# A change to a kernel

A Trainium2 kernel in raw Bass. Each change is traced through the code before it is run; then its result is given, and at the end why.

## The inputs

From the reference program:

~~~python
kernel_name = 'mk_vit_tower_cls_d1_tok_img256_0c0ded'
~~~

The reference program's inputs, by name, type and shape:

~~~text
x: float32 [16, 256, 56, 56]
cls_tok: float32 [1, 1, 256]
L0_tok_w1: float32 [768, 256]
L0_tok_b1: float32 [768]
L0_tok_w2: float32 [256, 256]
L0_tok_b2: float32 [256]
L0_tok_pos_emb: float32 [7, 7]
L0_attn_t: float32 [4]
L0_attn_w_qkv: float32 [256, 384]
L0_attn_mem_kv: float32 [2, 4, 32, 4]
L0_attn_w_out: float32 [128, 256]
L0_attn_b_out: float32 [256]
L0_attn_g_out: float32 [256]
L0_attn_g_pre: float32 [256]
L0_ffn_attention_mask: float32 [8, 1, 1, 4096]
L0_ffn_wr: float32 [256, 1]
L0_ffn_br: float32 [1]
L0_ffn_w1: float32 [256, 1024]
L0_ffn_b1: float32 [1024]
L0_ffn_w2: float32 [1024, 256]
L0_ffn_b2: float32 [256]
~~~

## The kernel

This version passes the check below. Parts that the changes do not touch are left out, as marked.

~~~python
from contextlib import ExitStack
import concourse.bass as bass
from concourse import mybir
from concourse.bass import ds
ALU = mybir.AluOpType
ACT = mybir.ActivationFunctionType
F32 = mybir.dt.float32
BF16 = mybir.dt.bfloat16
FP16 = mybir.dt.float16
I32 = mybir.dt.int32
AX = mybir.AxisListType.X
NB, C, HT, WD = 16, 256, 56, 56
WS, NH, E = 4, 8, 32
NWR = HT // WS
STEP = WS * WD
NTOK = HT * WD + 1
BLK = 32
NJ = STEP // BLK
TT = STEP // 2
KC = C // 128
NS = NB * NWR
HID, NMEM = 128, 4
# ... lines 23 to 26 left out
NSEL = NB * KK
NPAIR = (NSEL + 255) // 256
SLOTS = NPAIR * 2
SEG = 400
LASTROW = NTOK - 7 * SEG
EPS = 1e-5
# ... lines 33 to 35 left out
QSC = float(E ** -0.5)
OUTLAG = 4 + NWR
RING = 20
CR = 4
def link(eng, ins, sem, value):
    ins.then_inc(sem, 1)
    eng.wait_ge(sem, value)
def pool_waits(nc, dot, n):
    nc.gpsimd.tensor_tensor(dot[:, n:n + 1], dot[:, 0:1], dot[:, 0:1], ALU.add)
# ... lines 45 to 74 stand in the diff
    out, x2d, wd, clsd = A["out"], A["x2d"], A["wd"], A["clsd"]
    with ExitStack() as ctx:
        def sb(name, shape, dt=F32):
            return ctx.enter_context(nc.sbuf_tensor(name, shape, dt))
        bank = [ctx.enter_context(nc.psum_tensor(f"bank{n}", [128, 512], F32)) for n in range(8)]
        P_QV, P_K, P_SC, P_PV, P_W2, P_T, P_LIN, P_LK = bank
        w1T = sb("w1T", [128, KC, 6, 128]); b1c = sb("b1c", [128, 6])
        w2T = sb("w2T", [128, KC, C]); b2r = sb("b2r", [128, C])
        tbl = sb("tbl", [128, 2, STEP]); posr = sb("posr", [128, STEP])
        ident = sb("ident", [128, 128])
# ... lines 85 to 93 stand in the diff
        smx = sb("smx", [128, 2 * NJ]); ssm = sb("ssm", [128, 2 * NJ]); srec = sb("srec", [128, 2 * NJ])
        pT = sb("pT", [128, 2, 2 * NJ, BLK])
# ... lines 96 to 98 left out
        mhalf = sb("mhalf", [TT, 4])
# ... lines 100 to 102 left out
        qraw = sb("qraw", [TT, 8, 32]); qmx = sb("qmx", [TT, 8]); qsh = sb("qsh", [TT, 8, 32])
        qex = sb("qex", [TT, 8, 32]); qsm = sb("qsm", [TT, 8]); qrc = sb("qrc", [TT, 8]); qs = sb("qs", [TT, 8, 32])
# ... lines 105 to 111 stand in the diff
        h2 = sb("h2", [TT, 2, C]); bst2 = sb("bst2", [TT, 2, 6]); mv2 = sb("mv2", [TT, 2, 2]); r2 = sb("r2", [TT, 2])
        x2 = sb("x2", [TT, 2, 2, C]); bs = sb("bs", [TT, 2, 2, C]); wj = sb("wj", [TT, 2, C])
        ws0 = sb("ws0", [TT, 2]); wsv = sb("wsv", [TT, 2, 2])
        clsq = sb("clsq", [128, 1]); clso = sb("clso", [1, 2, C]); pdot = sb("pdot", [1, 8]); vdot = sb("vdot", [1, 4])
# ... lines 116 to 127 stand in the diff
        x_ld, st_d = (S["x_ld0"], S["x_ld1"]), (S["st_d0"], S["st_d1"])
        def stored(eng, e, s):
            eng.wait_ge(st_d[e], (s - e) * 24 + 48)
        def credit(eng, who):
            for n in steps[who]:
                eng.sem_inc(S[n], CR)
# ... lines 134 to 161 left out
        def group(ap):
            return ap[:].rearrange("p (g o) -> p g o", o=1).broadcast_to([ap.shape[0], ap.shape[1], 32])
# ... lines 164 to 186 left out
        with nc.Block() as block:
            @block.sync
            def _(sp):
                for dst, name in loads:
                    sp.dma_start(dst[:], A[name]).then_inc(S["w_ld"], 16)
                sp.dma_start(kcst[:, 1:1 + NMEM], A["memk"]).then_inc(S["w_ld"], 16)
                sp.dma_start(vst[1:1 + NMEM, 2 * NWR, :], A["memv"]).then_inc(S["w_ld"], 16)
                sp.dma_start(wd, A["wpad"]).then_inc(S["w_ld"], 16)
                sp.wait_ge(S["w_ld"], W_ALL)
            @block.vector
            def _(dve):
                dve.wait_ge(S["w_ld"], W_ALL)
                n = [0]
                def lnk(ins, k=None):
# ... lines 201 to 208 stand in the diff
                    lnk(nc.vector.tensor_copy(hh[:, 0, t, :], clsr[:]))
                layer_norm_1(hh[:, 0], 0, lnk, lambda name: (S["ini"], 1), lambda: dve.wait_ge(S["set_g"], 5),
# ... lines 211 to 213 left out
                dve.wait_ge(S["set_p"], 1)
                nc.vector.tensor_copy(xnT[:].rearrange("p k t -> p (k t)"), P_T[:, 0:KC * STEP]).then_inc(S["ini"], 1)
                dve.wait_ge(S["set_p"], 2)
# ... lines 217 to 225 left out
                nc.vector.tensor_tensor(qs[:], qex[:], group(qrc), ALU.mult).then_inc(S["ini"], 1)
                dve.wait_ge(S["set_p"], 3)
# ... lines 228 to 230 left out
            def _(act):
                act.wait_ge(S["ini"], 5)
                nc.scalar.activation(qex[:], qsh[:], ACT.Exp).then_inc(S["set_a"], 1)
                credit(act, "scalar")
# ... lines 235 to 240 stand in the diff
                lin_qv(pe)
                lin_k(pe).then_inc(S["set_p"], 1)
                pe.wait_ge(S["ini"], 6)
                transpose_q(pe).then_inc(S["set_p"], 1)
# ... lines 245 to 247 left out
            def _(pool):
                nc.gpsimd.memset(qblk[:], 0.0).then_inc(S["set_g"], 1)
                nc.gpsimd.memset(vblk[:], 0.0).then_inc(S["set_g"], 1)
                nc.gpsimd.memset(pdot[:], 0.0).then_inc(S["set_g"], 1)
                nc.gpsimd.memset(mhalf[:], -0.5).then_inc(S["set_g"], 1)
                pool.wait_ge(S["set_g"], 4)
                pool.wait_ge(S["ini"], 1)
                nc.gpsimd.tensor_tensor(pwo[:], pwi[:], mhalf[:], ALU.pow).then_inc(S["set_g"], 1)
                credit(pool, "gpsimd")
        with nc.Block() as block:
            @block.sync
            def _(sp):
                for e in range(2):
                    sp.sem_inc(st_d[e], 48)
# ... lines 262 to 267 stand in the diff
                            .then_inc(x_ld[1 - e], 16)
# ... lines 269 to 286 stand in the diff
                for e in range(2):
                    sp.wait_ge(st_d[e], 48 + 24 * NS)
                sp.wait_ge(S["cls_st"], 16 * NB)
# ... lines 290 to 354 stand in the diff
                def body(F, b, i, e, on):
                    if "mix" in on:
# ... lines 357 to 359 left out
                        for m in range(2):
                            ins = nc.scalar.activation(
                                oT[:, m, :].rearrange("p (r w c) -> p r w c", r=WS, c=WS),
                                P_PV[:, m * STEP:(m + 1) * STEP].rearrange("p (w r c) -> p r w c", r=WS, c=WS), ACT.Copy)
# ... lines 364 to 385 stand in the diff
                            .then_inc(S["ctx_e"], 1)
                    if "lin" in on:
                        s = F - 3
                        at(act, "tx_ps", s)
# ... lines 390 to 402 stand in the diff
                        for t in range(2):
                            ins = nc.scalar.activation(s1[:, ds(ring(F, 2, 2 * C) + t * C, C)], hh[:, e, t, :],
                                                       ACT.Identity, bias=nmr[:, e, t:t + 1], scale=asc[:, e, t:t + 1])
# ... lines 406 to 415 stand in the diff
                        for g in range(8):
                            act.wait_ge(S["ctx_t"], b * 8 - 8 + g + 1)
                            act.wait_ge(S["ctx_ps"], b * 8 - 8 + g + 1)
                            src = P_LK if g % 2 else P_K
# ... lines 420 to 424 left out
                        nc.scalar.activation(kT[:, NTOK - 1:KCOL], kcst[:], ACT.Copy).then_inc(S["kc_d"], 1)
                    if "lin" in on:
# ... lines 427 to 429 left out
                        nc.scalar.activation(qraw[:].rearrange("p (t g) d -> p t (g d)", t=2), p_lin3[:, :, 0:128],
                                             ACT.Copy).then_inc(S["q_cp"], 1)
                        i3 = i - 3 if not isinstance(i, int) or i >= 3 else i - 3 + NWR
                        nc.scalar.activation(vst[:, ds(i3 * 2, 2), :], p_lin3[:, :, 128:256], ACT.Copy)\
                            .then_inc(S["v_cp"], 1)
                        at(act, "lk_ps", s)
                        nc.scalar.activation(kT[:, ds(i3 * STEP, STEP)], P_LK[:, 0:STEP], ACT.Copy)\
                            .then_inc(S["k_cp"], 1)
                    if "tq" in on:
                        s = F - 4
# ... lines 440 to 450 stand in the diff
                def project(e, f, P, name):
# ... lines 452 to 457 left out
                def body(F, b, i, e, on):
                    if "attn" in on:
# ... lines 460 to 468 left out
                        ins.then_inc(S["sc_ps"], 1)
                    if "mix" in on:
# ... lines 471 to 474 left out
                        for n in range(2 * NJ):
                            ins = nc.tensor.matmul(P_PV[:, n * BLK:(n + 1) * BLK],
                                                   vblk[:, e, n, :, :].rearrange("p h q -> p (h q)"),
                                                   pT[:, e, n, :], start=True, stop=True)
# ... lines 479 to 489 stand in the diff
                        at(pe, "o_t", s)
# ... lines 491 to 496 left out
                    if "lin" in on:
                        s = F - 3
                        at(pe, "xn_d", s)
# ... lines 500 to 513 stand in the diff
                        for t in range(2):
                            ins = nc.tensor.matmul(P_K[0:TT, t * C:(t + 1) * C], qc[:, e, t * TT:(t + 1) * TT], Mw[:],
                                                   start=True, stop=True)
                        ins.then_inc(S["o2_ps"], 1)
                    if "ctx" in on:
                        pe.wait_ge(S["ctx_e"], b)
# ... lines 520 to 526 stand in the diff
                            if g >= 2:
                                pe.wait_ge(S["ctx_n"], b * 8 - 8 + g - 1)
                            P = P_LK if g % 2 else P_K
                            if g < 7:
                                for q in range(4):
                                    c0 = (4 * g + q) * TT
                                    ins = nc.tensor.transpose(P[0:TT, q * 128:(q + 1) * 128], kT[:, c0:c0 + TT], ident[:])
                            else:
                                ins = nc.tensor.transpose(P[0:1 + NMEM, 0:128], kT[:, NTOK - 1:KCOL], ident[:])
                            ins.then_inc(S["ctx_t"], 1)
# ... lines 537 to 565 left out
                    if "tq" in on:
# ... lines 567 to 569 left out
                        transpose_q(pe).then_inc(S["tq_ps"], 1)
                schedule(pe, body)
            @block.vector
            def _(dve):
                def body(F, b, i, e, on):
                    if "ctx" in on:
                        at(dve, "k_cp", F - 4)
# ... lines 577 to 583 stand in the diff
                        last_row = isinstance(i, int) and i == 0
# ... lines 585 to 590 left out
                        ins.then_inc(S["sm_a"], 1)
                        at(dve, "sm_a", s)
# ... lines 593 to 598 stand in the diff
                        at(dve, "s1_d", s - 2)
# ... lines 600 to 602 left out
                        ins.then_inc(S["h_a"], 1)
# ... lines 604 to 672 stand in the diff
                        nc.vector.tensor_copy(clso[0:1, 0, :], P_LIN[0:1, 0:C]).then_inc(S["cls_c"], 1)
                    if "lin" in on:
                        s = F - 3
                        at(dve, "q_cp", s)
# ... lines 677 to 687 stand in the diff
            @block.sync
            def _(sp):
                sp.dma_start(ob[0:G, 0, :], clsd).then_inc(S["fin_ld"], 16)
                sp.wait_ge(S["fin_d"], 8)
                sp.dma_start(out[:, 0, :], bs[0:G, 0, 0, :]).then_inc(S["fin_st"], 16)
                sp.dma_start(x2d[:, 0, :], x2[0:G, 0, 0, :]).then_inc(S["fin_st"], 16)
                sp.dma_start(wd[:, 0:1], wsv[0:G, 0, 0:1], allow_slow_non_contiguous=True)\
                    .then_inc(S["fin_st"], 16)
                sp.wait_ge(S["fin_st"], 48)
            @block.gpsimd
            def _(pool):
                pool.wait_ge(S["fin_d"], 2)
                nc.gpsimd.tensor_tensor(ors[0:G, 0:1], onr[0:G, 0:1], mhalf[0:G, 0:1], ALU.pow).then_inc(S["fin_p"], 1)
                pool.wait_ge(S["fin_d"], 7)
                nc.gpsimd.tensor_tensor(r2[0:G, 0:1], v2[0:G, 0:1], mhalf[0:G, 0:1], ALU.pow).then_inc(S["fin_p"], 1)
            @block.scalar
            def _(act):
                act.wait_ge(S["fin_d"], 1)
                nc.scalar.activation(osq[0:G, 0, :], ob[0:G, 1, :], ACT.Square, scale=float(C) ** -0.5,
                                     accum_out=oss[0:G, 0:1]).then_inc(S["fin_a"], 1)
            @block.vector
            def _(dve):
                n = [0]
                def lnk(ins):
# ... lines 712 to 718 stand in the diff
                lnk(nc.vector.scalar_tensor_tensor(out=ou[0:G, 0, :], in0=ob[0:G, 1, :], scalar=ors[0:G, 0:1],
# ... lines 720 to 724 left out
                dve.wait_ge(S["fin_p"], 2)
                nc.vector.tensor_scalar(x2[0:G, 0, 0, :], h2[0:G, 0, :], mv2[0:G, 0, 0:1], r2[0:G, 0:1],
                                        ALU.subtract, ALU.mult).then_inc(S["fin_x"], 1)
# ... lines 728 to 734 left out
def select_program(nc, A, ctx):
    wd = A["wd"]
    def sb(name, shape, dt=F32):
        return ctx.enter_context(nc.sbuf_tensor(name, shape, dt))
    ids = sb("ids", [128, SLOTS], I32)
    with ExitStack() as tmp:
        def tb(name, shape, dt=F32):
            return tmp.enter_context(nc.sbuf_tensor(name, shape, dt))
# ... lines 743 to 757 left out
        S = {n: tmp.enter_context(nc.semaphore("sel_" + n)) for n in "ld c cn cp n r rd pr prd l0 l mm lst".split()}
# ... lines 759 to 761 left out
        with nc.Block() as block:
# ... lines 763 to 771 left out
                def lnk(ins, v):
                    link(dve, ins, S["c"], v)
# ... lines 774 to 827 left out
            def _(pe):
# ... lines 829 to 839 left out
                def add(q, v, start, stop):
# ... lines 841 to 852 left out
def feed_forward_program(nc, A, ids):
    with ExitStack() as ctx:
        def sb(name, shape, dt=F32):
            return ctx.enter_context(nc.sbuf_tensor(name, shape, dt))
# ... lines 857 to 865 left out
        S = {n: ctx.enter_context(nc.semaphore("ff_" + n)) for n in
             "dot ld ix g0 g1 xt xc h0 h1 h2 h3 e y ya ym wc w s0 s1".split()}
# ... lines 868 to 879 left out
        with nc.Block() as block:
# ... lines 881 to 933 left out
            def _(pe):
                def turn(p, e):
                    pe.wait_ge(g[e], (p - e) * 16 + 32)
                    pe.wait_ge(S["xc"], p + 2)
                    for t in range(2):
                        for k in range(KC):
                            ins = nc.tensor.transpose(P_X[:, k * 256 + t * 128:k * 256 + (t + 1) * 128],
                                                      xg[:, e, t, k * 128:(k + 1) * 128], idn[:])
                    ins.then_inc(S["xt"], 1)
                def up(p, e):
                    pe.wait_ge(S["xc"], p + 3)
                    for n in range(4):
                        pe.wait_ge(S["e"], (p + 1) * 4 + n + 1)
                        for m in range(2):
                            for k in range(KC):
                                hb = 2 * n + m
                                ins = nc.tensor.matmul(P_H[n][:, m * 256:(m + 1) * 256], w1[:, k, hb * 128:(hb + 1) * 128],
                                                       xgT[:, e, k, :], start=(k == 0), stop=(k == KC - 1))
                        ins.then_inc(S[f"h{n}"], 1)
                def down(p, e):
                    pe.wait_ge(S["ya"], p + 1)
                    pe.wait_ge(S["e"], (p + 2) * 4 + 4)
                    for t in range(2):
                        for hb in range(NHB):
                            ins = nc.tensor.matmul(P_Y[e][:, t * C:(t + 1) * C], hT[:, e, hb, t * 128:(t + 1) * 128],
                                                   w2[:, hb, :], start=(hb == 0), stop=(hb == NHB - 1))
                    ins.then_inc(S["y"], 1)
# ... lines 961 to 963 left out
                turn(0, 0)
# ... lines 965 to 976 stand in the diff
                act.wait_ge(S["ld"], 16 * len(loads))
                act.sem_inc(S["e"], 8)
                def body(p, e, last):
                    act.wait_ge(S["y"], p + 1)
                    for n in range(4):
                        act.wait_ge(S[f"h{n}"], p + 1)
                        for m in range(2):
                            hb = 2 * n + m
                            ins = nc.scalar.activation(hT[:, e, hb, :], P_H[n][:, m * 256:(m + 1) * 256],
                                                       ACT.Gelu_apprx_tanh, bias=b1[:, hb:hb + 1])
                        ins.then_inc(S["e"], 1)
                pairs(act, body)
            @block.vector
            def _(dve):
                dve.wait_ge(S["ld"], 16 * len(loads))
                dve.sem_inc(S["xc"], 2)
# ... lines 993 to 1002 stand in the diff
                        ins = nc.vector.tensor_tensor_reduce(wsj[:, t, :], xg[:, e, t, :], wr[:], 1.0, 0.0, ALU.mult,
                                                             ALU.add, wg[:, t:t + 1])
                    ins.then_inc(S["w"], 1)
                    dve.wait_ge(S["w"], p + 3)
                    nc.vector.tensor_scalar(wgb[:, e, :], wg[:], br[:, 0:1], None, ALU.add).then_inc(S["wc"], 1)
                def second(p, e, last):
                    dve.wait_ge(S["y"], p + 3)
                    nc.vector.tensor_tensor(yb[:, e], P_Y[e][:].rearrange("p (t c) -> p t c", t=2),
                                            b2[:].rearrange("p (o c) -> p o c", o=1).broadcast_to([128, 2, C]), ALU.add)\
                        .then_inc(S["ya"], 1)
                    dve.wait_ge(S["ya"], p + 3)
                    dve.wait_ge(S["wc"], p + 3)
                    dve.wait_ge(st[e], (p - e) * 16 + 0) if not isinstance(p, int) or p >= 2 else None
# ... lines 1016 to 1028 stand in the diff
    f = {n: np.asarray(a) for n, a in inputs.items()}
    x = np.concatenate([f["x"][:, :, WS // 2:], f["x"][:, :, :WS // 2]], axis=2)
# ... lines 1031 to 1097 left out
~~~

## The check

Each version is built for the chip and then run in the instruction-level simulator with its race detector on. The run must end, and the outputs must be finite and agree with the reference within bounds. A version can fail by a data race, a semaphore race, a deadlock, NaN or inf, wrong values, a read of memory that it has not written, or a refusal by the build. The simulator fills memory that was never written with NaN and refuses most reads of bytes that still belong to an earlier tile.

## Change 1, to the kernel above

~~~diff
--- before.py
+++ after.py
@@ -45,30 +45,38 @@
 def schedule(eng, body):
     stages = ("proj", "attn", "mix", "lin", "tq")
     every = set(stages)
+    def ctx(i):
+        return {"ctx"} if i == 3 else set()
     for f in range(6):
         body(f, 0, f, f % 2, {n for lag, n in enumerate(stages) if f >= lag})
     with eng.Fori(6, NWR - 1, 2) as i:
         body(i, 0, i, 0, every)
         body(i + 1, 0, i + 1, 1, every)
-    for i in range(4):
-        body(NWR + i, 1, i, i % 2, every | ({"ctx"} if i == 3 else set()))
-    with eng.Fori(1, NB - 1) as b:
+    for i in range(6):
+        body(NWR + i, 1, i, i % 2, every | {n for n, k in (("out", 4), ("fin", 5)) if i >= k} | ctx(i))
+    every = every | {"out", "fin"}
+    with eng.Fori(6, NWR - 1, 2) as i:
+        body(i + NWR, 1, i, 0, every)
+        body(i + (NWR + 1), 1, i + 1, 1, every)
+    for i in range(6):
+        body(2 * NWR + i, 2, i, i % 2, every | ctx(i))
+    with eng.Fori(2, NB - 1) as b:
         base = eng.snap(b * NWR)
-        with eng.Fori(4, NWR - 1, 2) as i:
+        with eng.Fori(6, NWR - 1, 2) as i:
             F = eng.snap(base + i)
-            body(F, b, i, 0, every | {"out"})
-            body(F + 1, b, i + 1, 1, every | {"out"})
-        for i in range(4):
-            body(base + NWR + i, b + 1, i, i % 2, every | {"out"} | ({"ctx"} if i == 3 else set()))
-    with eng.Fori(4, NWR - 1, 2) as i:
-        body(i + (NS - NWR), NB - 1, i, 0, every | {"out"})
-        body(i + (NS - NWR + 1), NB - 1, i + 1, 1, every | {"out"})
-    for i in range(4):
-        on = {n for lag, n in enumerate(stages) if i < lag}
-        body(NS + i, NB, i, i % 2, on | {"out"} | ({"ctx"} if i == 3 else set()))
-    with eng.Fori(4, 3 + NWR, 2) as i:
-        body(i + NS, NB, i, 0, {"out"})
-        body(i + (NS + 1), NB, i + 1, 1, {"out"})
+            body(F, b, i, 0, every)
+            body(F + 1, b, i + 1, 1, every)
+        for i in range(6):
+            body(base + NWR + i, b + 1, i, i % 2, every | ctx(i))
+    with eng.Fori(6, NWR - 1, 2) as i:
+        body(i + (NS - NWR), NB - 1, i, 0, every)
+        body(i + (NS - NWR + 1), NB - 1, i + 1, 1, every)
+    for i in range(6):
+        body(NS + i, NB, i, i % 2, {n for lag, n in enumerate(stages) if i < lag} | {"out", "fin"} | ctx(i))
+    with eng.Fori(6, 3 + NWR, 2) as i:
+        body(i + NS, NB, i, 0, {"out", "fin"})
+        body(i + (NS + 1), NB, i + 1, 1, {"out", "fin"})
+    body(NS + 4 + NWR, NB, 4 + NWR, 0, {"fin"})
 def ring(F, lag, size):
     return ((F - lag) % RING) * size
 def attention_program(nc, A):
@@ -85,9 +93,9 @@
         gpre = sb("gpre", [128, KC]); wlin = sb("wlin", [128, KC, 3 * HID])
         wout = sb("wout", [128, C]); hmask = sb("hmask", [128, 128])
         bor = sb("bor", [128, C]); gor = sb("gor", [128, C]); wrr = sb("wrr", [128, C]); brr = sb("brr", [128, 1])
+        bvr = sb("bvr", [128, 2, TT])
         xw = sb("xw", [128, 2, KC, STEP])
-        qlin = sb("qlin", [128, 2, STEP]); klin = sb("klin", [128, 2, 2, STEP])
-        vlin = sb("vlin", [128, 2, STEP]); vtr = sb("vtr", [128, 2, STEP])
+        klin = sb("klin", [128, 2, 2, STEP])
         qblk = sb("qblk", [128, 2, 2 * NJ, 4, BLK]); vblk = sb("vblk", [128, 2, 2 * NJ, 4, BLK])
         sc = sb("sc", [128, 2 * NJ, BLK]); scs = sb("scs", [128, 2 * NJ, BLK])
         pr = sb("pr", [128, 2 * NJ, BLK]); prn = sb("prn", [128, 2 * NJ, BLK])
@@ -105,7 +113,7 @@
         kT = sb("kT", [128, KCOL]); kcst = sb("kcst", [128, 1 + NMEM])
         vst = sb("vst", [TT, 2 * NWR + 1, HID]); kN = sb("kN", [TT, 2, 4 * 128])
         kmx = sb("kmx", [128, 1]); nkmx = sb("nkmx", [128, 1]); ksum = sb("ksum", [128, 1]); krc = sb("krc", [128, 1])
-        ctxT = sb("ctxT", [128, 128]); Mw = sb("Mw", [128, C])
+        ctxT = sb("ctxT", [128, 128]); Mw = sb("Mw", [128, C]); Mq = sb("Mq", [128, C]); boq = sb("boq", [128, C])
         qc = sb("qc", [128, 2, STEP])
         ob = sb("ob", [TT, 2, C]); osq = sb("osq", [TT, 2, C]); oss = sb("oss", [TT, 2])
         onr = sb("onr", [TT, 2]); ors = sb("ors", [TT, 2]); v2 = sb("v2", [TT, 2]); ou = sb("ou", [TT, 2, C])
@@ -116,12 +124,12 @@
         clss = sb("clss", [TT, C]); clsr = sb("clsr", [TT, C])
         S = {}
         steps = dict(tensor="q_ps k_ps v_ps sc_ps pv_ps w2_ps tx_ps lin_ps lk_ps tq_ps o2_ps".split(),
-                     scalar="q_lin k_lin v_lin sm_e o_t xnt q_cp v_cp k_cp qm_e q_t o2_q s1_d".split(),
-                     vector="v_tr sm_a sm_s sm_p sm_t h_a ln_v v2_d ln_s xn_d qm_s qm_d o2_a u_d x2_d w_dn".split(),
-                     gpsimd="ln_p or_p r2_p qb vb qc_d h2_d bs_d".split())
+                     scalar="qb k_lin sm_e o_t xnt q_cp v_cp k_cp qm_e q_t o2_q s1_d".split(),
+                     vector="vb sm_a sm_s sm_p sm_t h_a ln_v v2_d ln_s xn_d qm_s qm_d u_d x2_d w_dn".split(),
+                     gpsimd="ln_p or_p r2_p qc_d h2_d bs_d".split())
         for n in sum(steps.values(), []) + ("or_c x_ld0 x_ld1 w_ld ini sm_c ln_c qm_c o2_c st_d0 st_d1 ctx_m ctx_e ctx_t "
                                             "ctx_n ctx_ps ctx_c ctx_x ctx_mp ctx_mw cls_ps cls_c cls_st kc_d "
-                                            "set_d set_p set_a set_g tbl_d fin_x fin_p fin_ld fin_d fin_a fin_st").split():
+                                            "bv_d bv_p set_d set_p set_a set_g tbl_d fin_x fin_p fin_ld fin_d fin_a fin_st").split():
             S[n] = ctx.enter_context(nc.semaphore(n))
         def at(eng, name, s):
             eng.wait_ge(S[name], s + (1 + CR))
@@ -201,8 +209,14 @@
                     n[0] += 1
                     link(dve, ins, S["set_d"], n[0])
                 lnk(nc.vector.memset(vdot[:], 0.0))
+                for m in range(2):
+                    ins = nc.vector.tensor_copy(bvr[:, m, :], b1c[:, 4 + m:5 + m].broadcast_to([128, TT]))
+                ins.then_inc(S["bv_d"], 1)
+                dve.wait_ge(S["bv_p"], 1)
+                lnk(nc.vector.tensor_tensor(b2r[0:TT], b2r[0:TT], P_W2[0:TT, 0:C], ALU.add))
                 for v in range(2):
                     nc.vector.tensor_tensor(tbl[:, v, :], tbl[:, v, :], posr[:], ALU.add).then_inc(S["tbl_d"], 1)
+                lnk(nc.vector.tensor_scalar(boq[:], bor[:], 1.0 / (HID // 32), None, ALU.mult))
                 for k in range(KC):
                     lnk(nc.vector.tensor_scalar(wlin[:, k, :], wlin[:, k, :], gpre[:, k:k + 1], None, ALU.mult))
                 for t in range(2):
@@ -235,6 +249,10 @@
             @block.tensor
             def _(pe):
                 pe.wait_ge(S["w_ld"], W_ALL)
+                pe.wait_ge(S["bv_d"], 1)
+                for m in range(2):
+                    ins = nc.tensor.matmul(P_W2[0:TT, 0:C], bvr[:, m, :], w2T[:, m, :], start=(m == 0), stop=(m == 1))
+                ins.then_inc(S["bv_p"], 1)
                 pe.wait_ge(S["ini"], 3)
                 transpose_xn(pe).then_inc(S["set_p"], 1)
                 pe.wait_ge(S["ini"], 4)
@@ -262,6 +280,11 @@
                 sp.dma_start(xw[:, 0], A["xw"][0]).then_inc(x_ld[0], 16)
                 o3, x3, w1d = A["out_rows"], x2d.rearrange("b n c -> (b n) c"), wd.rearrange("b n -> (b n)")
                 def body(F, b, i, e, on):
+                    if "fin" in on:
+                        s = F - OUTLAG - 1
+                        bo = b - 1 if not isinstance(i, int) or i > OUTLAG - NWR else b - 2
+                        r0 = s * STEP + bo + 1
+                        w0 = s * STEP + bo * (8 * SEG - NWR * STEP) + 1
                     if "proj" in on:
                         at(sp, "v_ps", F - 1)
                         sp.dma_start(xw[:, 1 - e:2 - e], A["xw"][ds(F + 1, 1)].rearrange("s p k t -> p s k t"))\
@@ -269,18 +292,15 @@
                     if "ctx" in on:
                         sp.wait_ge(S["cls_c"], b)
                         sp.dma_start(clsd[ds(b - 1, 1), :], clso[0:1, 0, :]).then_inc(S["cls_st"], 16)
-                    if "out" in on:
-                        s = F - OUTLAG
-                        bo = b - 1 if not isinstance(i, int) or i >= 4 else b - 2
-                        r0 = s * STEP + bo + 1
+                    if "fin" in on:
+                        e = 1 - e
                         at(sp, "bs_d", s)
                         sp.dma_start(o3[ds(r0, STEP), :].rearrange("(t p) c -> p t c", p=TT), bs[:, e])\
                             .then_inc(st_d[e], 16)
-                        at(sp, "x2_d", s)
+                        at(sp, "w_dn", s)
                         sp.dma_start(x3[ds(r0, STEP), :].rearrange("(t p) c -> p t c", p=TT), x2[:, e])\
                             .then_inc(st_d[e], 16)
-                        at(sp, "w_dn", s)
-                        sp.dma_start(w1d[ds(s * STEP + bo * (8 * SEG - NWR * STEP) + 1, STEP)]
+                        sp.dma_start(w1d[ds(w0, STEP)]
                                      .rearrange("(t p) -> p t", p=TT), wsv[:, e, :],
                                      allow_slow_non_contiguous=True).then_inc(st_d[e], 16)
                 schedule(sp, body)
@@ -290,65 +310,39 @@
                 sp.wait_ge(x_ld[0], 8 * NS + 16)
             @block.gpsimd
             def _(pool):
-                def blocks(dst, src, dot):
-                    pool_waits(nc, pdot, dot)
-                    for h in range(4):
-                        r = slice(32 * h, 32 * h + 32)
-                        ins = nc.gpsimd.tensor_copy(dst[r, :, h, :], src[r].rearrange("p m (j q) -> p (m j) q", q=BLK))
-                    return ins
                 def body(F, b, i, e, on):
                     if "out" in on:
                         s = F - OUTLAG
-                        if "proj" in on:
-                            at(pool, "vb", F - 1)
                         at(pool, "q_t", s)
                         at(pool, "o2_ps", s - 2)
-                        pool_waits(nc, pdot, 2)
+                        pool_waits(nc, pdot, 1)
                         nc.gpsimd.tensor_copy(qc[:, e, :], qTs[:, ds(ring(F, OUTLAG, STEP), STEP)])\
                             .then_inc(S["qc_d"], 1)
-                    if "proj" in on:
-                        at(pool, "q_lin", F)
-                        at(pool, "sc_ps", F - 2)
-                        if "out" in on:
-                            at(pool, "qc_d", F - OUTLAG)
-                            at(pool, "bs_d", F - OUTLAG - 1)
-                        else:
-                            at(pool, "vb", F - 1)
-                        blocks(qblk[:, e], qlin, 1).then_inc(S["qb"], 1)
+                    if "fin" in on:
+                        at(pool, "v2_d", F - OUTLAG - 1)
+                        nc.gpsimd.tensor_tensor(r2[:], v2[:], mhalf[:, 0:2], ALU.pow).then_inc(S["r2_p"], 1)
                     if "mix" in on:
-                        s = F - 2
-                        at(pool, "ln_v", s)
-                        if "proj" in on:
-                            at(pool, "qb", F)
+                        at(pool, "ln_v", F - 2)
                         nc.gpsimd.tensor_tensor(pwo[:], pwi[:], mhalf[:], ALU.pow).then_inc(S["ln_p"], 1)
-                    if "proj" in on:
-                        at(pool, "v_tr", F)
-                        at(pool, "pv_ps", F - 2)
-                        if "mix" in on:
-                            at(pool, "ln_p", F - 2)
-                        else:
-                            at(pool, "qb", F)
-                        blocks(vblk[:, e], vtr, 4).then_inc(S["vb"], 1)
+                    if "fin" in on:
+                        s = F - OUTLAG - 1
+                        at(pool, "x2_d", s)
+                        at(pool, "h2_d", s)
+                        stored(pool, 1 - e, s)
+                        nc.gpsimd.tensor_tensor(bs[:, 1 - e], h2[:], x2[:, 1 - e], ALU.add).then_inc(S["bs_d"], 1)
                     if "out" in on:
                         s = F - OUTLAG
-                        if "proj" in on:
-                            at(pool, "vb", F)
                         at(pool, "o2_q", s)
-                        pool_waits(nc, pdot, 3)
+                        pool_waits(nc, pdot, 2)
                         nc.gpsimd.tensor_scalar(onr[:], oss[:], TINY2, None, ALU.max).then_inc(S["or_c"], 1)
                         pool.wait_ge(S["or_c"], s + 1)
                         nc.gpsimd.tensor_tensor(ors[:], onr[:], mhalf[:, 0:2], ALU.pow).then_inc(S["or_p"], 1)
                         at(pool, "u_d", s)
                         at(pool, "s1_d", s)
                         at(pool, "x2_d", s - 1)
+                        at(pool, "bs_d", s - 1)
                         nc.gpsimd.tensor_tensor(h2[:].rearrange("p t c -> p (t c)"), ou[:].rearrange("p t c -> p (t c)"),
                                                 s1[:, ds(ring(F, OUTLAG, 2 * C), 2 * C)], ALU.add).then_inc(S["h2_d"], 1)
-                        at(pool, "v2_d", s)
-                        nc.gpsimd.tensor_tensor(r2[:], v2[:], mhalf[:, 0:2], ALU.pow).then_inc(S["r2_p"], 1)
-                        at(pool, "x2_d", s)
-                        at(pool, "h2_d", s)
-                        stored(pool, e, s)
-                        nc.gpsimd.tensor_tensor(bs[:, e], h2[:], x2[:, e], ALU.add).then_inc(S["bs_d"], 1)
                 schedule(pool, body)
             @block.scalar
             def _(act):
@@ -364,22 +358,32 @@
                         ins.then_inc(S["o_t"], 1)
                     if "proj" in on:
                         at(act, "q_ps", F)
-                        at(act, "qb", F - 1)
-                        for m in range(2):
-                            ins = nc.scalar.activation(qlin[:, m, :], P_QV[:, m * STEP:(m + 1) * STEP], ACT.Identity,
-                                                       bias=b1c[:, m:m + 1])
-                        ins.then_inc(S["q_lin"], 1)
+                        at(act, "sc_ps", F - 2)
+                        for h in range(4):
+                            r = slice(32 * h, 32 * h + 32)
+                            for m in range(2):
+                                ins = nc.scalar.activation(
+                                    qblk[r, e, m * NJ:(m + 1) * NJ, h, :],
+                                    P_QV[r, m * STEP:(m + 1) * STEP].rearrange("p (j q) -> p j q", q=BLK),
+                                    ACT.Identity, bias=b1c[r, m:m + 1])
+                        ins.then_inc(S["qb"], 1)
+                    if "attn" in on:
+                        s = F - 1
+                        at(act, "sm_s", s)
+                        at(act, "sm_p", s - 1)
+                        nc.scalar.activation(pr[:], scs[:], ACT.Exp).then_inc(S["sm_e"], 1)
+                    if "tq" in on:
+                        s = F - 4
+                        at(act, "qm_s", s)
+                        at(act, "qm_d", s - 1)
+                        nc.scalar.activation(qex[:], qsh[:], ACT.Exp).then_inc(S["qm_e"], 1)
+                    if "proj" in on:
                         at(act, "k_ps", F)
                         at(act, "sc_ps", F - 2)
                         for m in range(2):
                             ins = nc.scalar.activation(klin[:, e, m, :], P_K[:, m * STEP:(m + 1) * STEP], ACT.Identity,
                                                        bias=b1c[:, 2 + m:3 + m])
                         ins.then_inc(S["k_lin"], 1)
-                    if "attn" in on:
-                        s = F - 1
-                        at(act, "sm_s", s)
-                        at(act, "sm_p", s - 1)
-                        nc.scalar.activation(pr[:], scs[:], ACT.Exp).then_inc(S["sm_e"], 1)
                     if "ctx" in on:
                         act.wait_ge(S["ctx_m"], b)
                         nc.scalar.activation(kT[:], kT[:], ACT.Exp, bias=nkmx[:, 0:1], accum_out=ksum[:, 0:1])\
@@ -390,13 +394,6 @@
                         at(act, "lk_ps", s - 1)
                         nc.scalar.activation(xnT[:].rearrange("p k t -> p (k t)"), P_T[:, 0:KC * STEP], ACT.Copy)\
                             .then_inc(S["xnt"], 1)
-                    if "proj" in on:
-                        at(act, "v_ps", F)
-                        at(act, "v_tr", F - 1)
-                        for m in range(2):
-                            ins = nc.scalar.activation(vlin[:, m, :], P_QV[:, m * STEP:(m + 1) * STEP], ACT.Identity,
-                                                       bias=b1c[:, 4 + m:5 + m])
-                        ins.then_inc(S["v_lin"], 1)
                     if "mix" in on:
                         s = F - 2
                         at(act, "ln_s", s)
@@ -406,10 +403,10 @@
                         ins.then_inc(S["s1_d"], 1)
                     if "out" in on:
                         s = F - OUTLAG
-                        at(act, "o2_a", s)
+                        at(act, "o2_ps", s)
                         at(act, "u_d", s - 1)
                         for t in range(2):
-                            ins = nc.scalar.activation(osq[:, t, :], ob[:, t, :], ACT.Square, scale=float(C) ** -0.5,
+                            ins = nc.scalar.activation(osq[:, t, :], P_K[0:TT, t * C:(t + 1) * C], ACT.Square, scale=float(C) ** -0.5,
                                                        accum_out=oss[:, t:t + 1])
                         ins.then_inc(S["o2_q"], 1)
                     if "ctx" in on:
@@ -440,11 +437,6 @@
                         at(act, "tq_ps", s)
                         nc.scalar.activation(qTs[:, ds(ring(F, 4, STEP), STEP)], P_T[:, 0:STEP], ACT.Copy)\
                             .then_inc(S["q_t"], 1)
-                    if "lin" in on:
-                        s = F - 3
-                        at(act, "qm_s", s)
-                        at(act, "qm_d", s - 1)
-                        nc.scalar.activation(qex[:], qsh[:], ACT.Exp).then_inc(S["qm_e"], 1)
                 schedule(act, body)
             @block.tensor
             def _(pe):
@@ -479,11 +471,11 @@
                         ins.then_inc(S["pv_ps"], 1)
                     if "proj" in on:
                         pe.wait_ge(x_ld[e], (F - e) * 8 + 16)
-                        at(pe, "v_lin", F - 1)
+                        at(pe, "vb", F - 1)
                         project(e, 0, P_QV, "q_ps")
                         at(pe, "k_lin", F - 1)
                         if "out" in on:
-                            at(pe, "o2_a", F - OUTLAG - 1)
+                            at(pe, "u_d", F - OUTLAG - 1)
                         project(e, 2, P_K, "k_ps")
                     if "mix" in on:
                         s = F - 2
@@ -500,14 +492,14 @@
                         at(pe, "q_t", s - 2)
                         transpose_xn(pe).then_inc(S["tx_ps"], 1)
                     if "proj" in on:
-                        at(pe, "q_lin", F)
+                        at(pe, "qb", F)
                         project(e, 4, P_QV, "v_ps")
                     if "out" in on:
                         s = F - OUTLAG
                         at(pe, "qc_d", s)
                         bo = b - 1 if not isinstance(i, int) or i >= 4 else b - 2
                         pe.wait_ge(S["ctx_mw"], bo + 1)
-                        at(pe, "o2_a", s - 1)
+                        at(pe, "u_d", s - 1)
                         if "proj" in on:
                             at(pe, "k_lin", F)
                         pe.wait_ge(S["ctx_n"], (bo + 1) * 8)
@@ -520,7 +512,7 @@
                         at(pe, "k_cp", F - 4)
                         at(pe, "k_lin", F) if "proj" in on else None
                         if "out" in on:
-                            at(pe, "o2_a", F - OUTLAG)
+                            at(pe, "u_d", F - OUTLAG)
                         at(pe, "q_cp", F - 4)
                         at(pe, "v_cp", F - 4)
                         def turn(g):
@@ -577,7 +569,7 @@
                         if not isinstance(b, int) or b > 1:
                             dve.wait_ge(S["kc_d"], b - 1)
                             dve.wait_ge(S["ctx_e"], b - 1)
-                        link(dve, nc.vector.tensor_reduce(kmx[:], kT[:], AX, ALU.max), S["ctx_c"], b * 2 - 1)
+                        link(dve, nc.vector.tensor_reduce(kmx[:], kT[:], AX, ALU.max), S["ctx_c"], b * 3 - 2)
                         nc.vector.tensor_scalar(nkmx[:], kmx[:], -1.0, None, ALU.mult).then_inc(S["ctx_m"], 1)
                     if "attn" in on:
                         s, p = F - 1, 1 - e
@@ -593,6 +585,35 @@
                         link(dve, nc.vector.tensor_reduce(smx[:], sc[:], AX, ALU.max), S["sm_c"], s * 3 + 1)
                         at(dve, "sm_e", s - 1)
                         nc.vector.tensor_tensor(scs[:], sc[:], group(smx), ALU.subtract).then_inc(S["sm_s"], 1)
+                    if "tq" in on:
+                        s = F - 4
+                        at(dve, "qm_e", s)
+                        link(dve, nc.vector.tensor_reduce(qsm[:], qex[:], AX, ALU.add), S["qm_c"], s * 3 + 2)
+                        link(dve, nc.vector.reciprocal(qrc[:], qsm[:]), S["qm_c"], s * 3 + 3)
+                        at(dve, "tq_ps", s - 1)
+                        nc.vector.tensor_tensor(qs[:], qex[:], group(qrc), ALU.mult).then_inc(S["qm_d"], 1)
+                    if "fin" in on:
+                        s = F - OUTLAG - 1
+                        at(dve, "h2_d", s)
+                        for t in range(2):
+                            ins = nc.vector.bn_stats(bst2[:, t, :], h2[:, t, :])
+                        link(dve, ins, S["o2_c"], s * 3 + 1)
+                        nc.vector.tensor_copy(vdot[:, 2:3], vdot[:, 0:1])
+                        for t in range(2):
+                            ins = nc.vector.bn_aggr(mv2[:, t, :], bst2[:, t, :])
+                        link(dve, ins, S["o2_c"], s * 3 + 2)
+                        nc.vector.tensor_scalar(v2[:], mv2[:, :, 1], EPS, None, ALU.add).then_inc(S["v2_d"], 1)
+                    if "attn" in on:
+                        s, p = F - 1, 1 - e
+                        at(dve, "sm_e", s)
+                        link(dve, nc.vector.tensor_reduce(ssm[:], pr[:], AX, ALU.add), S["sm_c"], s * 3 + 2)
+                        link(dve, nc.vector.reciprocal(srec[:], ssm[:]), S["sm_c"], s * 3 + 3)
+                        nc.vector.tensor_tensor(prn[:], pr[:], group(srec), ALU.mult).then_inc(S["sm_p"], 1)
+                    if "attn" in on:
+                        at(dve, "sm_p", s)
+                        at(dve, "pv_ps", s - 2)
+                        nc.vector.transpose(pT[:, p].rearrange("p n q -> p (n q)"),
+                                            prn[:].rearrange("p n q -> p (n q)")).then_inc(S["sm_t"], 1)
                     if "mix" in on:
                         s = F - 2
                         at(dve, "w2_ps", s)
@@ -604,69 +625,50 @@
                         at(dve, "h_a", s)
                         layer_norm_1(hh[:, e], e, lambda ins, k: link(dve, ins, S["ln_c"], s * 5 + k),
                                      lambda name: (S[name], 1), lambda: at(dve, "ln_p", s), lambda: at(dve, "tx_ps", s - 1))
-                    if "attn" in on:
-                        s, p = F - 1, 1 - e
-                        at(dve, "sm_e", s)
-                        link(dve, nc.vector.tensor_reduce(ssm[:], pr[:], AX, ALU.add), S["sm_c"], s * 3 + 2)
-                        link(dve, nc.vector.reciprocal(srec[:], ssm[:]), S["sm_c"], s * 3 + 3)
-                        nc.vector.tensor_tensor(prn[:], pr[:], group(srec), ALU.mult).then_inc(S["sm_p"], 1)
-                    if "attn" in on:
-                        at(dve, "sm_p", s)
-                        at(dve, "pv_ps", s - 2)
-                        nc.vector.transpose(pT[:, p].rearrange("p n q -> p (n q)"),
-                                            prn[:].rearrange("p n q -> p (n q)")).then_inc(S["sm_t"], 1)
-                    if "proj" in on:
-                        at(dve, "v_lin", F)
-                        at(dve, "vb", F - 1)
-                        nc.vector.transpose(vtr[:].rearrange("p m q -> p (m q)"),
-                                            vlin[:].rearrange("p m q -> p (m q)")).then_inc(S["v_tr"], 1)
-                    if "out" in on:
-                        s = F - OUTLAG
-                        at(dve, "o2_ps", s)
-                        at(dve, "o2_q", s - 1)
-                        nc.vector.tensor_tensor(
-                            ob[:], P_K[0:TT, :].rearrange("p (t c) -> p t c", t=2),
-                            bor[0:TT, :].rearrange("p (o c) -> p o c", o=1).broadcast_to([TT, 2, C]), ALU.add)\
-                            .then_inc(S["o2_a"], 1)
-                        at(dve, "or_p", s)
-                        at(dve, "h2_d", s - 1)
-                        for t in range(2):
-                            ins = nc.vector.scalar_tensor_tensor(out=ou[:, t, :], in0=ob[:, t, :], scalar=ors[:, t:t + 1],
-                                                                 in1=gor[0:TT, :], op0=ALU.mult, op1=ALU.mult)
-                        ins.then_inc(S["u_d"], 1)
-                        at(dve, "h2_d", s)
-                        for t in range(2):
-                            ins = nc.vector.bn_stats(bst2[:, t, :], h2[:, t, :])
-                        link(dve, ins, S["o2_c"], s * 3 + 1)
-                        nc.vector.tensor_copy(vdot[:, 2:3], vdot[:, 0:1])
-                        for t in range(2):
-                            ins = nc.vector.bn_aggr(mv2[:, t, :], bst2[:, t, :])
-                        link(dve, ins, S["o2_c"], s * 3 + 2)
-                        nc.vector.tensor_scalar(v2[:], mv2[:, :, 1], EPS, None, ALU.add).then_inc(S["v2_d"], 1)
+                    if "fin" in on:
+                        s, o = F - OUTLAG - 1, 1 - e
                         at(dve, "r2_p", s)
                         at(dve, "bs_d", s - 2)
-                        stored(dve, e, s)
+                        stored(dve, o, s)
                         for t in range(2):
-                            ins = nc.vector.tensor_scalar(x2[:, e, t, :], h2[:, t, :], mv2[:, t, 0:1], r2[:, t:t + 1],
+                            ins = nc.vector.tensor_scalar(x2[:, o, t, :], h2[:, t, :], mv2[:, t, 0:1], r2[:, t:t + 1],
                                                           ALU.subtract, ALU.mult)
                         ins.then_inc(S["x2_d"], 1)
                         at(dve, "x2_d", s)
                         for t in range(2):
-                            ins = nc.vector.tensor_tensor_reduce(wj[:, t, :], x2[:, e, t, :], wrr[0:TT, :], 1.0, 0.0, ALU.mult,
+                            ins = nc.vector.tensor_tensor_reduce(wj[:, t, :], x2[:, o, t, :], wrr[0:TT, :], 1.0, 0.0, ALU.mult,
                                                                  ALU.add, ws0[:, t:t + 1])
                         link(dve, ins, S["o2_c"], s * 3 + 3)
-                        nc.vector.tensor_scalar(wsv[:, e, :], ws0[:], brr[0:TT, 0:1], None, ALU.add).then_inc(S["w_dn"], 1)
+                        nc.vector.tensor_scalar(wsv[:, o, :], ws0[:], brr[0:TT, 0:1], None, ALU.add).then_inc(S["w_dn"], 1)
+                    if "proj" in on:
+                        at(dve, "v_ps", F)
+                        at(dve, "pv_ps", F - 2)
+                        for h in range(4):
+                            r = slice(32 * h, 32 * h + 32)
+                            ins = nc.vector.transpose(vblk[r, e, :, h, :],
+                                                      P_QV[r, 0:2 * STEP].rearrange("p (n q) -> p n q", q=BLK))
+                        ins.then_inc(S["vb"], 1)
+                    if "out" in on:
+                        s = F - OUTLAG
+                        at(dve, "or_p", s)
+                        at(dve, "h2_d", s - 1)
+                        for t in range(2):
+                            ins = nc.vector.scalar_tensor_tensor(out=ou[:, t, :], in0=P_K[0:TT, t * C:(t + 1) * C], scalar=ors[:, t:t + 1],
+                                                                 in1=gor[0:TT, :], op0=ALU.mult, op1=ALU.mult)
+                        ins.then_inc(S["u_d"], 1)
                     if "ctx" in on:
                         dve.wait_ge(S["ctx_e"], b)
                         if not isinstance(b, int) or b > 1:
                             dve.wait_ge(S["ctx_mw"], b - 1)
-                        link(dve, nc.vector.reciprocal(krc[:], ksum[:]), S["ctx_c"], b * 2)
+                        link(dve, nc.vector.reciprocal(krc[:], ksum[:]), S["ctx_c"], b * 3 - 1)
                         dve.wait_ge(S["ctx_ps"], b * 8 + 2)
                         nc.vector.tensor_tensor(ctxT[:], P_LIN[:, 0:128], hmask[:], ALU.mult).then_inc(S["ctx_x"], 1)
                         dve.wait_ge(S["ctx_mp"], b)
                         if "out" in on:
                             at(dve, "o2_ps", F - OUTLAG)
-                        nc.vector.tensor_scalar(Mw[:], P_LIN[:, 256:512], krc[:, 0:1], QSC, ALU.mult, ALU.mult).then_inc(S["ctx_mw"], 1)
+                        link(dve, nc.vector.tensor_scalar(Mq[:], P_LIN[:, 256:512], krc[:, 0:1], QSC, ALU.mult, ALU.mult),
+                             S["ctx_c"], b * 3)
+                        nc.vector.tensor_tensor(Mw[:], Mq[:], boq[:], ALU.add).then_inc(S["ctx_mw"], 1)
                         dve.wait_ge(S["cls_ps"], b)
                         if not isinstance(b, int) or b > 1:
                             dve.wait_ge(S["cls_st"], b * 16 - 16)
@@ -677,11 +679,6 @@
                         link(dve, nc.vector.tensor_reduce(qmx[:], qraw[:], AX, ALU.max), S["qm_c"], s * 3 + 1)
                         at(dve, "qm_e", s - 1)
                         nc.vector.tensor_tensor(qsh[:], qraw[:], group(qmx), ALU.subtract).then_inc(S["qm_s"], 1)
-                        at(dve, "qm_e", s)
-                        link(dve, nc.vector.tensor_reduce(qsm[:], qex[:], AX, ALU.add), S["qm_c"], s * 3 + 2)
-                        link(dve, nc.vector.reciprocal(qrc[:], qsm[:]), S["qm_c"], s * 3 + 3)
-                        at(dve, "tq_ps", s - 1)
-                        nc.vector.tensor_tensor(qs[:], qex[:], group(qrc), ALU.mult).then_inc(S["qm_d"], 1)
                 schedule(dve, body)
         G = NB
         with nc.Block() as block:
@@ -712,7 +709,7 @@
                     n[0] += 1
                     link(dve, ins, S["fin_d"], n[0])
                 dve.wait_ge(S["fin_ld"], 16)
-                lnk(nc.vector.tensor_tensor(ob[0:G, 1, :], ob[0:G, 0, :], bor[0:G], ALU.add))
+                lnk(nc.vector.tensor_copy(ob[0:G, 1, :], ob[0:G, 0, :]))
                 dve.wait_ge(S["fin_a"], 1)
                 lnk(nc.vector.tensor_scalar(onr[0:G, 0:1], oss[0:G, 0:1], TINY2, None, ALU.max))
                 dve.wait_ge(S["fin_p"], 1)
@@ -965,12 +962,18 @@
                 up(0, 0)
                 turn(1, 1)
                 up(1, 1)
+                turn(2, 0)
                 down(0, 0)
-                with pe.Fori(2, NPAIR - 1, 2) as p:
+                with pe.Fori(2, NPAIR - 3, 2) as p:
                     for e in range(2):
-                        turn(p + e, e)
                         up(p + e, e)
+                        turn(p + e + 1, 1 - e)
                         down(p + e - 1, 1 - e)
+                up(NPAIR - 2, 0)
+                turn(NPAIR - 1, 1)
+                down(NPAIR - 3, 1)
+                up(NPAIR - 1, 1)
+                down(NPAIR - 2, 0)
                 down(NPAIR - 1, 1)
             @block.scalar
             def _(act):
@@ -993,10 +996,11 @@
                 dve.sem_inc(S["ya"], 2)
                 dve.sem_inc(S["w"], 2)
                 dve.sem_inc(S["wc"], 2)
-                def first(p, e, last):
+                def turned(p, e):
                     dve.wait_ge(S["xt"], p + 3)
                     dve.wait_ge(S["h3"], p - 1) if not isinstance(p, int) or p >= 2 else None
                     nc.vector.tensor_copy(xgT[:, e].rearrange("p k t -> p (k t)"), P_X[:]).then_inc(S["xc"], 1)
+                def weigh(p, e):
                     dve.wait_ge(g[e], (p - e) * 16 + 32)
                     dve.wait_ge(S["wc"], p + 2)
                     for t in range(2):
@@ -1016,13 +1020,22 @@
                     for t in range(2):
                         ins = nc.vector.tensor_scalar(ym[:, e, t, :], yb[:, e, t, :], wgb[:, e, t:t + 1], None, ALU.mult)
                     ins.then_inc(S["ym"], 1)
-                first(0, 0, False)
-                first(1, 1, False)
+                turned(0, 0)
+                weigh(0, 0)
+                turned(1, 1)
+                weigh(1, 1)
+                turned(2, 0)
                 second(0, 0, False)
-                with dve.Fori(2, NPAIR - 1, 2) as p:
+                weigh(2, 0)
+                with dve.Fori(2, NPAIR - 3, 2) as p:
                     for e in range(2):
-                        first(p + e, e, False)
+                        turned(p + e + 1, 1 - e)
                         second(p + e - 1, 1 - e, False)
+                        weigh(p + e + 1, 1 - e)
+                turned(NPAIR - 1, 1)
+                second(NPAIR - 3, 1, False)
+                weigh(NPAIR - 1, 1)
+                second(NPAIR - 2, 0, False)
                 second(NPAIR - 1, 1, True)
 def lay_out(inputs):
     import numpy as np
~~~

### Trace

1. Hunks in order.
- `schedule`: new stage "fin", one step after "out"; unrolled heads grow from 4 to 6 steps, with a last extra body.
- Buffers: `bvr`, `Mq`, `boq` in; `qlin`, `vlin`, `vtr` out.
- `steps` lists: `qb` goes to scalar, `vb` to vector; `o2_a`, `q_lin`, `v_lin`, `v_tr` vanish; `bv_d`, `bv_p` are added to the other semaphore names, outside `steps`.
- Setup: V bias folded into `b2r` through P_W2; `boq` = `bor`/4.
- sync: stores move to "fin", slot 1-e.
- gpsimd: block copies dropped, h2/r2/bs reordered.
- scalar: writes `qblk` from P_QV; the q exp moves to "tq"; `osq` reads P_K.
- tensor: waits renamed to `vb`, `qb`, `u_d`.
- vector: transposes P_QV into `vblk`, splits out/fin, adds `Mq`, `ctx_c` counts by 3.
- Final block: `bor` add becomes a copy.
- Feed-forward: `turn`/`turned` run one pair earlier, `weigh` split off.

2. Schedule counts. NWR=14, NS=224, OUTLAG=18. "out" first appears at F=14+4=18, s=0; "fin" at F=19, s=0. `Fori(6, 13, 2)` gives i=6..12, so i+1 reaches 13. The b loop starts at 2, after unrolled F=28..33, and base+6=34 follows. The tail runs F=224..229, then 230..241 (out s=223), then F=242: fin s=223, e=0, slot 1, parity right. Every s appears once in both stages.

3. Does the store address use the right batch? F=14b+i gives s=14(b-1)+i-5, so i>=5 belongs to b-1. The code has `i > OUTLAG - NWR`, that is i>4. At F=32, b=2, i=4: s=13 and bo=0. Correct. `e = 1 - e` stands after the "proj" load has used e, and before the stores.

4. Setup fold. PE waits `w_ld` and `bv_d`, multiplies `bvr` [128,112] by `w2T` into P_W2[0:112, 0:256], start on m=0, stop on m=1. DVE waits `bv_p` before the add. Neither side waits on `bv_d` or `bv_p` again afterwards. Softmax rows sum to one, so the V bias passes unchanged to the W2 input, and b2 + bv·W2 is the same sum. `b2r` is loaded before `W_ALL`. PE's later printed setup work does not touch P_W2 before this read. Algebra holds.

5. `bor` fold. q is softmaxed per head over 32, so 128 rows of `qc` sum to 4; `boq` = `bor`/(128//32) then contributes `bor`. QSC scales `Mq` only, before the add. `Mq` is written with a `link` at `ctx_c` b*3, after b*3-2 and b*3-1; from b=1 these are 1,2,3, next 4,5,6. The class row comes from P_LIN[0:1, 0:C]; its matmul is left out, but the final block dropping `bor` fits a product with `Mw`.

6. P_QV and its blocks. ACT writes `qblk[r, e, m*NJ:(m+1)*NJ, h, :]`, [32,7,32], from P_QV[r] with matching bias partitions; off-diagonal zeros remain from the memset. It waits `sc_ps` F-2 for the slot. PE's v projection waits `qb` F, DVE waits `v_ps` F, and the next q projection waits `vb` F-1. So each change of owner of the bank is ordered. DVE's transpose output [32,14,32] keeps n=(m j), the order the removed copy used. A float32 PSUM read by VectorE is legal by the Trainium skill's PSUM page; it does not say whether this transpose form takes a strided 3-D output, and nothing printed refuses it.

7. P_K. Now ACT reads it for `osq`, DVE for `ou`. Can both read at once, which the Trainium skill's PSUM page counts as a collision? DVE waits `or_p` s; pool makes that after `o2_q` s. Ordered. PE's next k projection waits `u_d` F-19, and o2 waits `u_d` s-1; `u_d` covers both readers. The ctx turns wait `u_d` F-18. `scalar_tensor_tensor` has one PSUM tensor input, as allowed.

8. h2 across two bodies. Pool at F: r2 after `v2_d` F-19, bs after `x2_d` and `h2_d` F-19, then h2 for F-18 after `x2_d` and `bs_d` F-19. So fin reads the old h2 before it is replaced. At F=19 the waits on s-1=-1 want 4, met by CR=4. `stored(pool, 1 - e, s)` for s=2, slot 0 wants 96: the initial 48 plus three DMAs of s=0. `o2_c` links are 3s+1, +2, +3, increasing.

9. q softmax moved. `qm_c` gets 3s+1 in lin at F, then 3s+2, 3s+3 in tq at F+1, before lin's 3(s+1)+1: monotone. `qsh` is rewritten after `qm_e` s-1, which DVE waited for earlier in that body. ACT's exp waits `qm_s` s and `qm_d` s-1.

10. A cycle in a middle body? DVE needs `sc_ps` F-1 (PE's start), `qm_e` F-4 (ACT after the attention exp), `h2_d` F-19 (pool's previous body), `w2_ps` F-2 (after ACT's `o_t`), `ln_p` (pool after r2, itself fed by `v2_d` earlier on DVE), `v_ps` F (after `qb` F), then `or_p`. Pool reaches `or_p` after bs, fed by DVE's x2, which precedes DVE's out part. In ctx bodies DVE's out part comes before the wait on `ctx_ps`, so PE's `u_d` wait is met. No cycle.

11. Feed-forward. `turn(2, 0)` wants `xc` 4: two initial plus turned(0), turned(1). turned(2) waits `h3` 1, up(0) done, so `xgT[0]` is free. weigh(2) after second(0) protects `wgb[0]`. Middle: up(p), turn(p+1) wants `xc` p+3, turned(p); second(p-1) wants `y` p+2, down(p-1), given one credit of two. That differs from the code's p+2 by nothing. End: PE's last turn is NPAIR-1, loop downs reach NPAIR-4, then NPAIR-3, -2, -1; DVE's seconds match.

12. Is the gather for pair 2 issued before the scatter of pair 0? turn(2) now precedes down(0). If pool put that gather behind `ym` of pair 0, PE would stop at `turn(2, 0)`. The gather lines are left out; DVE's weigh(0) and PE's turn(0) both precede, so the xg slot itself is free in time.

13. Space falls: 5376 bytes per partition go, 896+1024+1024 come. Forecast: no printed line fails. The riskiest new accesses are the DVE reads of P_QV, closed by `at(pe, "vb", F - 1)`, and the early turn, whose gather order is unseen.

Verdict before the run: it passes the check (chance of passing: 71 in 100).

### Result

The version passed the check.

## Why change 1 passed

A near version deadlocked:

~~~text
DeadlockException: Deadlock detected!
simulate(): machine quiescent with 6 timeline(s) still parked — deadlock:
  Core 0: DVE waits for PE, PE waits for DVE.
  The program has branches, so an instruction said to be still to come may never run.
  Core 0: DVE is stuck at I-8605 (TensorTensor, kernel.py:657): ctx_ps (Sem159) is 10 and must be >= 18. PE I-5557 (Matmult, kernel.py:533) would add 1, but comes 12 instructions after I-5544, where PE is stuck; 23 more instructions would add to it.
[cut]
~~~

From that version to this one:

~~~diff
--- before.py
+++ after.py
@@ -649,4 +649,12 @@
                                                       P_QV[r, 0:2 * STEP].rearrange("p (n q) -> p n q", q=BLK))
                         ins.then_inc(S["vb"], 1)
+                    if "out" in on:
+                        s = F - OUTLAG
+                        at(dve, "or_p", s)
+                        at(dve, "h2_d", s - 1)
+                        for t in range(2):
+                            ins = nc.vector.scalar_tensor_tensor(out=ou[:, t, :], in0=P_K[0:TT, t * C:(t + 1) * C], scalar=ors[:, t:t + 1],
+                                                                 in1=gor[0:TT, :], op0=ALU.mult, op1=ALU.mult)
+                        ins.then_inc(S["u_d"], 1)
                     if "ctx" in on:
                         dve.wait_ge(S["ctx_e"], b)
@@ -666,12 +674,4 @@
                             dve.wait_ge(S["cls_st"], b * 16 - 16)
                         nc.vector.tensor_copy(clso[0:1, 0, :], P_LIN[0:1, 0:C]).then_inc(S["cls_c"], 1)
-                    if "out" in on:
-                        s = F - OUTLAG
-                        at(dve, "or_p", s)
-                        at(dve, "h2_d", s - 1)
-                        for t in range(2):
-                            ins = nc.vector.scalar_tensor_tensor(out=ou[:, t, :], in0=P_K[0:TT, t * C:(t + 1) * C], scalar=ors[:, t:t + 1],
-                                                                 in1=gor[0:TT, :], op0=ALU.mult, op1=ALU.mult)
-                        ins.then_inc(S["u_d"], 1)
                     if "lin" in on:
                         s = F - 3
~~~

The place most easily broken is the order of DVE's "out" and "ctx" parts. PE's ctx block holds `at(pe, "u_d", F - OUTLAG)` before its turns, because even turns overwrite `P_K`, which DVE still reads for `ou`. DVE's ctx block holds `dve.wait_ge(S["ctx_ps"], b * 8 + 2)`, which needs those turns. So `u_d` of the same body must be posted before that wait. In the passing version the `scalar_tensor_tensor` into `ou[:, t, :]` with `ins.then_inc(S["u_d"], 1)` precedes `if "ctx" in on:`.

The near version had that block after ctx. At b = 1 (F = 17) "out" is off, so PE has no `u_d` wait there and the two waits do not meet. At b = 2, F = 31, s = 13, PE wants `u_d` at 18, while 4 credits and s = 0 to 12 give 17. DVE sits at I-8605 wanting `ctx_ps` 18 with 10 present; 18 is `b * 8 + 2` for b = 2. The message gives the cycle "DVE waits for PE, PE waits for DVE" and places PE at I-5544 without naming its semaphore; the `u_d` wait is likely.

The deciding rule comes from the code and message: an in-order queue must post what the other queue's earlier wait needs before its own wait on that queue.

On a chip. No chip run of this version is shown, and a pass in the simulator leaves that open.

The trace in hindsight. The forecast was right. Step 10 decided it: "DVE's out part comes before the wait on `ctx_ps`" is the order the near version lacked.

Step 8 is false in "At F=19 the waits on s-1=-1 want 4": s-1 = -1 occurs at F = 18; at F = 19 s-1 = 0 and the waits want 5.

Step 11 is false in "given one credit of two": `second(p-1)` wants `y` p+2, and downs 0 to p-1 give p, so both credits are needed.

Steps 5 (class row) and 12 (gather order) rested on left-out lines. The pass settles both in the simulator, along with step 6's doubt about the strided transpose.

To carry over. When a reader of a PSUM bank moves on one engine, check that its release is posted before that engine's next wait on the queue that needs the release. Test the first iteration in which both stages are on, not only the first one of the loop.
